# A change to a kernel

A Trainium2 kernel in Tile. Each change is traced through the code before it is run; then its result is given, and at the end why.

## The inputs

From the reference program:

~~~python
kernel_name = 'mk_conv_seq_d2_conv_nhwc256_1bb9ec'
~~~

The reference program's inputs, by name, type and shape:

~~~text
x: float32 [4, 64, 64, 256]
L0_conv_Wq: float32 [256, 32]
L0_conv_bq: float32 [32]
L0_conv_Wk: float32 [256, 32]
L0_conv_bk: float32 [32]
L0_conv_Wv: float32 [256, 256]
L0_conv_bv: float32 [256]
L0_conv_gamma: float32 []
L1_conv_w_perc: float32 [768, 1, 3, 3]
L1_conv_b_perc: float32 [768]
L1_conv_w_up1: float32 [512, 768, 1, 1]
L1_conv_b_up1: float32 [512]
L1_conv_w_up2: float32 [256, 512, 1, 1]
L1_conv_b_up2: float32 [256]
L1_conv_w_qkv: float32 [768, 256]
L1_conv_b_qkv: float32 [768]
~~~

## The kernel

This version passes the check below. Parts that the changes do not touch are left out, as marked.

~~~python
from contextlib import ExitStack
from itertools import chain
import concourse.bass as bass
import concourse.tile as tile
from concourse import mybir
from concourse.masks import make_identity
from concourse._compat import with_exitstack
F32 = mybir.dt.float32
AF = mybir.ActivationFunctionType
ALU = mybir.AluOpType
AX = mybir.AxisListType
PSUM = bass.MemoryType.PSUM
P = 128
B, H, W, C = 4, 64, 64, 256
N = H * W
CQK = C // 8
CH = C // P
HP, WP = H + 2, W + 2
NB = 512
RB = NB // W
NBLK = N // NB
NT = N // P
TPB = NB // P
TAPS = 9
KR, KW = 4, W // 2
HALO = KR // 2
QR, QW = KR + 2, KW + 1
UP = KR // 2 + 1
MULT = 3
NPC = MULT * CH
HID = 2 * C
NHC = HID // P
NEG = -1.0e30
GRP = P // CQK
NG = NT // GRP
# ... lines 36 to 41 stand in the diff
def attention_then_perception_kernel(
    ctx: ExitStack,
    tc: tile.TileContext,
# ... lines 45 to 48 left out
    b_v: bass.AP,
# ... lines 50 to 60 left out
):
    nc = tc.nc
    const = ctx.enter_context(tc.tile_pool(name="const", bufs=1))
    def loaded(src, name, shape=None, queue=None):
        t = const.tile(list(shape or src.shape), F32, tag=name, name=name)
        (queue or nc.sync).dma_start(out=t, in_=src)
        return t
# ... lines 68 to 70 left out
    def unshifted():
        fctx = ExitStack()
        pool = fctx.enter_context(tc.tile_pool(name="fast", bufs=1))
# ... lines 74 to 76 left out
        def tile_of(shape, tag, name, bufs=1):
            return pool.tile(shape, F32, tag=tag, name=name, bufs=bufs)
        def bank(tag, name):
            return psum.tile([P, NB], F32, tag=tag, name=name, bufs=2)
        turns = ["m"]
# ... lines 82 to 93 stand in the diff
        wv = loaded(w_v, "wv", queue=nc.scalar)
# ... lines 95 to 101 stand in the diff
                out=bqk2[r * CQK : (r + 1) * CQK, :], in_=b_qk[:, r % 2 : r % 2 + 1]
            )
        renew(2)
        renew(3)
        nc.gpsimd.memset(ones, 1.0)
# ... lines 107 to 113 stand in the diff
            m = near[r * KW : (r + 1) * KW]
            for half in range(2):
                for sign in (1, -1):
# ... lines 117 to 124 left out
        ident = tile_of([P, NB], "lsum", "ident")[:, :P]
# ... lines 126 to 128 left out
        for q in range(0, P, SQ):
            part = fold[q : q + SQ].rearrange("p (j r) -> p j r", r=SQ)
            nc.gpsimd.affine_select(
                out=part, in_=part, compare_op=ALU.not_equal, fill=1.0,
                base=0, pattern=[[0, P // SQ], [-1, SQ]], channel_multiplier=1,
            )
        def watch(values):
            n = values.free_size()
            for i in range(0, n, C):
                at = watched[:, : min(C, n - i)]
                nc.gpsimd.tensor_tensor(at, at, values[:, i : min(n, i + C)], ALU.add)
        queries, keys, values, staged = {}, {}, {}, {}
        packed = tc.dram_tile([CQK, B * N], F32, name="packed")
        def fetch(s):
            b, g = divmod(s, NBLK)
            if 2 <= s < NBLK:
                if s == 2:
                    both = tile_of([P, NHC, NB], "hid", "xc_2_3")
                    staged[2], staged[3] = both[:, :CH], both[:, CH:]
                elif s == NBLK - 1:
                    t = tile_of([P, CH, UP + RB, W], "lq", f"xc_{s}")
                    staged[s] = t[:, :, UP:, :].rearrange("p c h w -> p c (h w)")
                elif s > 3:
                    t = tile_of([P, CH, 2, HALO + RB, KW], "h", f"xc_{s}", 3)
                    staged[s] = t.rearrange("p c a h w -> p (c a h w)")[:, : CH * NB].rearrange(
                        "p (c n) -> p c n", c=CH
                    )
# ... lines 156 to 170 stand in the diff
                for r in range(2):
                    nc.tensor.matmul(
                        ps[2 * r * CQK : 2 * (r + 1) * CQK, :],
# ... lines 174 to 176 left out
            st = tile_of([P, NB], "st", f"st_{s}")
            nc.scalar.activation(st, ps, AF.Identity, bias=bqk2)
            if s == 0:
                queries[0] = tile_of([P, NB], "qa", "qa_0", 2)
                for j in range(GRP):
                    nc.sync.dma_start(
                        out=queries[0][j * CQK : (j + 1) * CQK, :], in_=st[:CQK, :]
# ... lines 184 to 190 stand in the diff
                        out=keys[s + r][j * CQK : (j + 1) * CQK, :],
                        in_=st[at + CQK : at + 2 * CQK, bass.ts(j, P)],
                    )
                if s + r:
                    nc.sync.dma_start(
                        out=packed[:, bass.ts(s + r, NB)], in_=st[at : at + CQK, :]
                    )
        def project_v(s, pair, tag="m"):
            xc = staged[s]
            if pair == 0:
                values[s] = tile_of([P, TPB, C], "v", f"v_{s}", NBLK + 1)
            ps = bank(tag, f"v_{s}_{pair}")
            for i in range(2):
                for kin in range(CH):
                    nc.tensor.matmul(
                        ps[:, i * C : (i + 1) * C],
# ... lines 207 to 217 stand in the diff
            return [lambda: project_v(s, 0), lambda: project_v(s, 1)] + pair
        def spread_queries(s):
            queries[s] = tile_of([P, NB], "qa", f"qa_{s}", 2)
            for j in range(GRP):
                nc.sync.dma_start(
                    out=queries[s][j * CQK : (j + 1) * CQK, :],
                    in_=packed[:, bass.ts(s, NB)],
                )
        energies, weights, sums, accs, lsums, lrdens = {}, {}, {}, {}, {}, {}
        parts_, inverses, turneds = {}, {}, {}
        DIRECT = NSLOT - LAG_HID - 1
        def energy(s, G):
            e = epsum.tile([P, GRP, NB], F32, tag="e", name=f"e_{s}_{G}", bufs=1)
            key = keys[s - s % NBLK + G]
            for j in range(GRP):
                rows = slice(j * CQK, (j + 1) * CQK)
                nc.tensor.matmul(
                    e[:, j, :], lhsT=key[rows, :], rhs=queries[s][rows, :],
# ... lines 236 to 238 left out
        def weight(s, G, half):
            p = tile_of([P, 2, NB], "p", f"p_{s}_{G}_{half}", 3)
# ... lines 241 to 255 left out
        def add_up(s, G, half):
            p = weights[s, G, half]
            if G == 0 and half == 0:
                sums[s] = tile_of([P, 2, NB], "den", f"den_{s}")
                nc.vector.tensor_copy(sums[s], p)
                return
            den = sums[s]
            nc.vector.tensor_tensor(den, den, p, ALU.add)
            if G == NG - 1 and half == 1:
                nc.vector.tensor_tensor(den[:, 0, :], den[:, 0, :], den[:, 1, :], ALU.add)
# ... lines 266 to 270 left out
        def partial_sums(s):
            a = shared(s)
            parts_[s] = tile_of([P, 2, NJ], "parts", f"parts_{s}")
            turneds[s] = tile_of([P, CH, NB], "xc", f"turned_{s}", 2)
            todo = [sums[s][:, 0, :]] + ([] if a is None else [lsums.pop(a)])
            for i, t in enumerate(todo):
                nc.vector.transpose(turneds[s][:, i, :], t)
                nc.vector.tensor_reduce(
                    parts_[s][:, i, :], squares(turneds[s][:, i, :]), axis=AX.X, op=ALU.add
                )
            watch(parts_[s][:, : len(todo), :].rearrange("p i j -> p (i j)"))
        def on_all(values, turned, out):
            nc.vector.tensor_copy(
                squares(turned), values.unsqueeze(2).to_broadcast([P, NJ, SQ])
# ... lines 285 to 291 stand in the diff
            given = parts_.pop(s).rearrange("p i j -> p (i j)")[:, :n]
            nc.tensor.matmul(ps, lhsT=fold, rhs=given, start=True, stop=True)
# ... lines 294 to 304 stand in the diff
                    nc.vector.scalar_tensor_tensor(
# ... lines 306 to 348 stand in the diff
                        acc, win, AF.Identity, bias=bperc[:, half, j : j + 1], scale=wt
# ... lines 350 to 372 stand in the diff
            ps = job_bank(f"hid_{s}_{d}")
            for i in range(NPC):
                nc.tensor.matmul(
                    ps, lhsT=wup1[:, i, bass.ts(d, P)], rhs=percs[s][i],
                    start=(i == 0), stop=(i == NPC - 1),
                )
            nc.scalar.activation(hids[s][:, d, :], ps, AF.Gelu, bias=bup1[:, d : d + 1])
        def below(s):
            hs[s] = tile_of([P, CH, 2, HALO + RB, KW], "h", f"h_{s}", 3)
            if s == 0:
                nc.vector.memset(hs[s][:, :, :, :HALO, :], 0.0)
            else:
                nc.scalar.copy(hs[s][:, :, :, :HALO, :], hs[s - 1][:, :, :, RB:, :])
            if s == NSLOT:
                nc.vector.memset(hs[s][:, :, :, HALO : 2 * HALO, :], 0.0)
# ... lines 388 to 394 stand in the diff
            for d in range(NHC):
                nc.tensor.matmul(
                    ps, lhsT=wup2[:, d, bass.ts(c, P)], rhs=hids[s][:, d, :],
                    start=(d == 0), stop=(d == NHC - 1),
                )
            for half in range(2):
                cols = slice(half * KW, (half + 1) * KW)
                nc.vector.scalar_tensor_tensor(
# ... lines 403 to 409 stand in the diff
        wg = pool.tile([P, CH, C], F32, tag="wg", name="wg")
        small = pool.tile([P, 2 * CH + 1], F32, tag="small", name="small")
# ... lines 412 to 424 stand in the diff
                        nc.tensor.transpose(
                            ps[:, d * C + kin * P : d * C + (kin + 1) * P],
                            w[:, kin, bass.ts(d, P)], ident,
                        )
                nc.vector.tensor_copy(t, ps.rearrange("p (d c) -> p d c", c=C))
                turned.append(t)
                yield
            wq, wk = turned
            ps = job_bank("wg")
            for kin in range(CH):
                for d in range(CH):
                    nc.tensor.matmul(
                        ps[:, kin * C : (kin + 1) * C],
                        lhsT=wq[:, d, bass.ts(kin, P)], rhs=wk[:, d, :],
# ... lines 439 to 441 left out
            yield
            ps = job_bank("small")
            nc.vector.memset(small, 0.0)
            bq, bk = blqk[:, :CH], blqk[:, CH:]
            for at, (w, b) in enumerate(((wk, bq), (wq, bk))):
                for i in range(CH):
                    for d in range(CH):
                        nc.tensor.matmul(
                            ps[:, 2 * at + i : 2 * at + i + 1],
                            lhsT=w[:, d, bass.ts(i, P)], rhs=b[:, d : d + 1],
# ... lines 452 to 461 left out
        def guide(s, i):
# ... lines 463 to 473 left out
            nc.scalar.activation(
                guides[0][:, i, UP:, :].rearrange("p h w -> p (h w)"), ps, AF.Identity,
                bias=bg[:, i : i + 1],
# ... lines 477 to 483 left out
        def border(s):
# ... lines 485 to 487 left out
            parts = [
# ... lines 489 to 491 left out
            if row is not None:
                parts.append((slice(n_side, n_side + W), lambda h: h[:, row]))
            for to, of in parts:
                for kin in range(CH):
                    nc.tensor.matmul(
                        ps[0:1, to], lhsT=wc[:, kin : kin + 1], rhs=of(pixels(s, kin)),
                        start=(kin == 0), stop=(kin == CH - 1),
                    )
            n = parts[-1][0].stop
            one = pad[0:1, :]
            nc.scalar.activation(one[:, :n], ps[0:1, :n], AF.Exp, bias=bc, scale=-(C**-0.5))
            nc.gpsimd.tensor_scalar(one[:, :n], one[:, :n], 3.0, None, ALU.mult)
            if row is not None:
                ends = one[:, n_side : n : W - 1]
                nc.gpsimd.tensor_scalar(ends, ends, 2.0 / 3.0, None, ALU.mult)
        def keys_of(s, t, half, kin):
            return hs[s][:, kin, half, t * KR : (t + 1) * KR, :].rearrange("p h w -> p (h w)")
        def local_values(s, t):
            ps = job_bank(f"lv_{s}_{t}")
# ... lines 511 to 516 left out
                    )
            for half in range(2):
                if s < NSLOT - 2:
# ... lines 520 to 526 stand in the diff
                if s >= NSLOT - 1:
                    square = tile_of([P, 2, NB], "den", f"lv_{s}_{t}_{half}_2")[:, 0, :C]
                    nc.gpsimd.tensor_tensor(square, lv, lv, ALU.mult)
                    watch(square)
        def pieces(s):
            return (
                ((s, 0), slice(0, 3), slice(3, 6)),
                ((s, 1), slice(1, 7), slice(0, 6)),
                ((s + 1, 0), slice(5, 8), slice(0, 3)),
            )
        def columns(half):
            return slice(half * (KW - 1), half * (KW - 1) + QW)
        def scores(s, half):
            g = s % NBLK
            ps = job_bank(f"s_{s}_{half}")
            tiles, rows, top = (2, QR, 0) if s < NSLOT else (1, UP, RB)
            n = tiles * rows * QW
            for t in range(tiles):
                for kin in range(CH):
                    nc.tensor.matmul(
                        ps[:, t * QR * QW : t * QR * QW + rows * QW].rearrange(
# ... lines 548 to 550 left out
                        rhs=guides[0][:, kin, top + t * KR : top + t * KR + rows, columns(half)],
                        start=(kin == 0), stop=(kin == CH - 1),
                    )
            if s < NSLOT - 2:
# ... lines 555 to 561 stand in the diff
                if s == NSLOT:
                    p = late[s][:, half * C : half * C + QR * QW]
            near_ws[s, half] = p.rearrange("p (t h w) -> p t h w", h=QR, w=QW)
            nc.scalar.activation(p[:, :n], ps[:, :n], AF.Exp, scale=C**-0.5)
            engine = nc.vector if s >= NSLOT - 2 else nc.gpsimd
            pv = p[:, :n].rearrange("p (t n) -> p t n", t=tiles)
            mask = near[:, half, :rows, :].rearrange("p h w -> p (h w)")
            engine.tensor_tensor(
                pv, pv, mask.unsqueeze(1).to_broadcast([P, tiles, rows * QW]), ALU.mult
            )
            if g == 0:
                nc.gpsimd.memset(p[P // 2 :, : UP * QW], 0.0)
                if s < NSLOT:
# ... lines 575 to 577 left out
        def local_sum(s):
            t = tile_of([P, NB], "lsum", f"lsum_{s}")
            tv = t.rearrange("p (h w) -> p h w", w=W)
            nc.gpsimd.memset(t, 0.0)
            for half in range(2):
                for (block, t_), rows, of in pieces(s):
                    to = tv[:, rows, columns(half)]
                    nc.gpsimd.tensor_tensor(to, to, near_ws[block, half][:, t_, of, :], ALU.add)
            one = t[0:1, :].rearrange("p (h w) -> p h w", w=W)
            edge = one[:, :, 0 : W : W - 1]
            nc.gpsimd.tensor_tensor(edge, edge, pad_side[0:1], ALU.add)
            row = edge_row(s)
            if row is not None:
                nc.gpsimd.tensor_tensor(one[:, row, :], one[:, row, :], pad_line[0:1], ALU.add)
            lsums[s] = t
        def local_total(s):
            ps = bank("acc", f"ld_{s}") if s >= DIRECT else job_bank(f"ld_{s}")
            totals[s] = ps
            if s < DIRECT:
                nc.tensor.matmul(ps, lhsT=ones, rhs=lsums.pop(s), start=True, stop=True)
                return
            pv = ps.rearrange("p (h w) -> p h w", w=W)
            todo = [
                (pv[:, rows, columns(half)], near_ws[block, half][:, t, of, :])
                for half in range(2) for (block, t), rows, of in pieces(s)
            ]
            todo.append((pv[:, :, 0 : W : W - 1], pad_side))
            if edge_row(s) is not None:
                todo.append((pv[:, edge_row(s), :], pad_line))
            for i, (to, p) in enumerate(todo):
                nc.tensor.matmul(
                    to, lhsT=ones, rhs=p, start=(i == 0), stop=(i == len(todo) - 1),
                    skip_group_check=True,
                )
        def local_reciprocal(s):
            inverse = tile_of([P, 2, NJ], "inverse", f"linverse_{s}")[:, 0, :]
# ... lines 614 to 620 stand in the diff
            b, g = divmod(s, NBLK)
            ps = job_bank(f"lo_{s}_{c}")
            pv = ps.rearrange("p (h w) -> p h w", w=W)
            todo = [(half, *piece) for half in range(2) for piece in pieces(s)]
            for i, (half, (block, t), rows, of) in enumerate(todo):
                nc.tensor.matmul(
                    pv[:, rows, columns(half)],
                    lhsT=lvs[block, t, half][:, bass.ts(c, P)],
# ... lines 629 to 635 stand in the diff
            engine, res = nc.gpsimd, o
            if s >= DIRECT and s != NSLOT - 2:
                if c == 0:
                    results[s] = tile_of([P, CH, NB], "xc", f"res_{s}", 2)
                engine, res = nc.vector, results[s][:, c, :]
            ov, rv = (t.rearrange("p (h a w) -> p h a w", a=2, w=KW) for t in (o, res))
            engine.tensor_tensor(rv, ov, pixels(s, c), ALU.add)
            nc.sync.dma_start(out=out[b, :, c, bass.ts(g, NB)], in_=res)
        def job(f, s, *args, n=NSLOT):
            return [lambda: f(s, *args)] if 0 <= s < n else []
        fetch(0)
        fetch(1)
# ... lines 648 to 655 stand in the diff
            project_v(1, i)
        project_qk(2)
        energy(0, 0)
        weight(0, 0, 0)
        weight(0, 0, 1)
# ... lines 661 to 666 stand in the diff
            fetch(s)
            fetch(s + 1)
            project_qk(s)
        early_jobs = [lambda: early(4), *projections(3), lambda: early(6)]
        early_jobs += [*projections(4)[:2], *projections(5), *projections(6)[:2], *projections(7)]
# ... lines 672 to 687 stand in the diff
            nxt = []
            if g == NBLK - 1 and b + 1 < B:
                nxt = [projections(slot + 1 + i) for i in range(NBLK)]
                for i in range(2):
# ... lines 692 to 711 stand in the diff
                ]
                conv = chain(conv, perceive(slot - 1, upper))
                n_steps += NPC * (TAPS - 1 + 3)
            for point in range(points):
                G, half = divmod(point, 2)
                after = slot + (G + 1) // NG, (G + 1) % NG
                if half == 0:
                    if G == NG // 2 and slot + 1 < NSLOT:
                        spread_queries(slot + 1)
                    if G == NG // 2:
                        for do in job(border, k - 1):
                            do()
                    if after[0] < NSLOT:
                        energy(*after)
                if after[0] < NSLOT:
                    weight(*after, half)
                for do in jobs[point]:
                    do()
                product(slot, G, half)
                if point == 0:
                    add_up(slot, 0, 0)
                if point < points - 1:
# ... lines 734 to 740 stand in the diff
                    next(combine)
                    blqk = loaded(b_lqk, "blqk")
                    wperc = loaded(w_perc, "wperc")
                    bperc = loaded(b_perc, "bperc")
# ... lines 745 to 750 stand in the diff
                if nxt and half == 1:
                    for do in nxt[G]:
                        do()
                    if slot and G + 2 < NBLK:
                        fetch(slot + 1 + G + 2)
            for _ in conv:
                pass
            if slot < NSLOT - 1:
                next(finish(slot))
# ... lines 760 to 764 left out
        last = NSLOT - 1
        conv = perceive(last, whole)
        def run(*jobs):
            for f, s, *args, steps in jobs:
                f(s, *args)
                for _ in range(steps):
                    next(conv, None)
        finishing = finish(last, ((0, 1), (1, RB)))
        next(finishing)
        run((guide, last - 2, 0, 0), (guide, last - 2, 1, 0))
        for _ in perceive(last - 1, lower):
            pass
        next(finishing)
        run(
            (scores, last - 2, 0, 0), (scores, last - 2, 1, 0),
            (hidden, last - 1, 0, 6), (hidden, last - 1, 1, 6), (hidden, last - 1, 2, 6),
            (local_total, last - 3, 0), (border, last - 2, 0), (hidden, last - 1, 3, 6),
            (update, last - 1, 0, 4), (update, last - 1, 1, 4), (local_values, last - 1, 0, 2),
            (guide, last - 1, 0, 2), (local_values, last - 1, 1, 2), (guide, last - 1, 1, 2),
            (scores, last - 1, 0, 2), (scores, last - 1, 1, 2), (local_total, last - 2, 0),
            (border, last - 1, 0),
        )
        for _ in conv:
            pass
        next(finishing)
        run(
            (hidden, last, 0, 0), (local_reciprocal, last - 3, 0), (hidden, last, 1, 0),
            (local_product, last - 3, 0, 0), (local_product, last - 3, 1, 0),
            (local_reciprocal, last - 2, 0), (hidden, last, 2, 0),
            (local_product, last - 2, 0, 0), (hidden, last, 3, 0), (local_product, last - 2, 1, 0),
            (update, last, 0, 0), (update, last, 1, 0), (below, NSLOT, 0),
            (local_values, last, 0, 0), (guide, last, 0, 0), (local_values, last, 1, 0),
            (guide, last, 1, 0), (local_values, NSLOT, 0, 0),
            (scores, last, 0, 0), (scores, last, 1, 0), (local_total, last - 1, 0),
            (local_reciprocal, last - 1, 0), (border, last, 0), (scores, NSLOT, 0, 0),
            (scores, NSLOT, 1, 0), (local_product, last - 1, 0, 0),
            (local_product, last - 1, 1, 0), (local_total, last, 0), (local_reciprocal, last, 0),
            (local_product, last, 0, 0), (local_product, last, 1, 0),
        )
        good = tile_of([P, 3], "good", "good")
        nc.vector.tensor_reduce(good[:, 0:1], watched, axis=AX.X, op=ALU.add)
        nc.vector.tensor_scalar(good[:, 1:2], good[:, 0:1], -WATCH_MAX, None, ALU.is_ge)
        nc.vector.scalar_tensor_tensor(
            good[:, 2:3], good[:, 0:1], WATCH_MAX, good[:, 1:2], ALU.is_le, ALU.mult
        )
        ps = bank("m", "good_sum")
# ... lines 811 to 817 stand in the diff
        xpool = sctx.enter_context(tc.tile_pool(name="x", bufs=2))
        ps_acc = sctx.enter_context(tc.tile_pool(name="ps_acc", bufs=4, space=PSUM))
# ... lines 820 to 823 left out
        def load_x(b):
            t = xpool.tile([P, CH, HP * WP], F32, tag="xp", name=f"xps_{b}")
            nc.sync.dma_start(out=t, in_=x[b])
# ... lines 827 to 832 stand in the diff
        nc.scalar.dma_start(out=bqk, in_=b_qk)
        ident = own.tile([P, P], F32, tag="ident", name="ident")
        make_identity(nc, ident)
        zrow = own.tile([P, WP], F32, tag="zrow", name="zrow")
        nc.gpsimd.memset(zrow, 0.0)
        mask = own.tile([P, 4, WP], F32, tag="mask", name="mask")
        nc.gpsimd.memset(mask, 0.0)
        for half in range(2):
            m = mask[half * W : (half + 1) * W]
            nc.gpsimd.affine_select(
                out=m, in_=m, compare_op=ALU.is_ge, fill=NEG,
                base=0, pattern=[[0, 4], [1, WP]], channel_multiplier=-1,
            )
            nc.gpsimd.affine_select(
                out=m, in_=m, compare_op=ALU.is_ge, fill=NEG,
                base=2, pattern=[[0, 4], [-1, WP]], channel_multiplier=1,
            )
            nc.gpsimd.memset(m[:, half, :], NEG)
        def layer0_shifted(b, xp, pool, ppool):
            xv = xp.rearrange("p c (h w) -> p c h w", w=WP)
            def tokens(kin, row, rows):
                return xv[:, kin, 1 + row : 1 + row + rows, 1 : 1 + W]
            qa = pool.tile([CQK + 1, N], F32, tag="qa", name=f"qas_{b}")
            ka = pool.tile([CQK + 1, N], F32, tag="ka", name=f"kas_{b}")
            v = pool.tile([P, NT, C], F32, tag="v", name=f"vs_{b}")
            nc.gpsimd.memset(ka[CQK : CQK + 1, :], 1.0)
            for g in range(NBLK):
                cols = bass.ts(g, NB)
                xc = ppool.tile([P, CH, NB], F32, tag="xc", name=f"xcs_{b}_{g}", bufs=2)
# ... lines 862 to 916 left out
            for g in range(NBLK):
# ... lines 918 to 942 left out
                rden = ppool.tile([P, NB], F32, tag="rden", name=f"rdens_{b}_{g}", bufs=1)
                nc.vector.reciprocal(rden, dps)
                for c in range(CH):
# ... lines 946 to 949 left out
                    dst = tokens(c, g * RB, RB)
# ... lines 951 to 953 left out
        def layer1_shifted(b, xp, pool):
            xv = xp.rearrange("p c (h w) -> p c h w", w=WP)
            hs, qs, ks, vbs, vas = {}, {}, {}, {}, {}
            def pointwise(k):
                perc = pool.tile([P, NPC, NB], F32, tag="perc", name=f"percs_{b}_{k}", bufs=2)
                for i in range(NPC):
                    half, j = divmod(i, MULT)
                    acc = perc[:, i, :].rearrange("p (h w) -> p h w", w=W)
                    for tap in range(TAPS):
                        dy, dx = divmod(tap, 3)
                        win = xv[:, half, k * RB + dy : k * RB + dy + RB, dx : dx + W]
# ... lines 965 to 973 left out
                hid = pool.tile([P, NHC, NB], F32, tag="hid", name=f"hids_{b}_{k}", bufs=2)
# ... lines 975 to 998 left out
            def project(k):
# ... lines 1000 to 1004 left out
                for i in range(2 * CH):
# ... lines 1006 to 1011 left out
                    if i < CH:
                        dst, src = q[:, i, :], ps
                    else:
                        dst = kk[:, i - CH, :, 1 : 1 + W]
# ... lines 1016 to 1049 left out
            def local_attention(k):
                va, vb, q = outer_values(k), vbs[k], qs[k]
                oT = [bank(ps_acc, "acc", f"oTs_{b}_{k}_{c}") for c in range(CH)]
                for t in range(TPB):
                    r = k * RB + 2 * t
                    s = bank(ps_m, "m", f"ss_{b}_{k}_{t}")
                    for slot, row, rows in ((0, r + 2, 1), (1, r - 1, 1), (2, r, 2)):
                        dst = s[:, slot * WP : (slot + rows) * WP]
                        lhsT = q[:, :, bass.ts(t, P)]
                        if not 0 <= row < H:
                            nc.tensor.matmul(
                                dst, lhsT=lhsT[:, 0, :], rhs=zrow, start=True, stop=True
                            )
                            continue
                        blk, at = divmod(row, RB)
                        for kin in range(CH):
                            nc.tensor.matmul(
                                dst, lhsT=lhsT[:, kin, :],
# ... lines 1068 to 1082 left out
                    rden = pool.tile([P, 1], F32, tag="rd1", name=f"rd1s_{b}_{k}_{t}", bufs=2)
# ... lines 1084 to 1094 left out
                    nc.scalar.copy(pTs.rearrange("p u n -> p (u n)"), pT[:, : 2 * P])
                    for c in range(CH):
                        for u, vals in ((0, va), (1, vb)):
                            nc.tensor.matmul(
                                oT[c][:, bass.ts(t, P)],
                                lhsT=vals[:, t, bass.ts(c, P)], rhs=pTs[:, u, :],
# ... lines 1101 to 1103 left out
                for c in range(CH):
                    nc.vector.tensor_tensor(o[:, c, :], oT[c], hs[k][:, c, :], ALU.add)
                nc.sync.dma_start(out=out[b, :, :, bass.ts(k, NB)], in_=o)
            for k in range(NBLK + 1):
                if k < NBLK:
# ... lines 1109 to 1113 left out
        for b in range(B):
            xp = xp_next
# ... lines 1116 to 1119 left out
            ) as ppool:
                layer0_shifted(b, xp, pool, ppool)
            with tc.tile_pool(name=f"l1_{b}", bufs=2) as pool:
# ... lines 1123 to 1129 stand in the diff
    import numpy as np
    import concourse.bacc as bacc
    from concourse.bass_utils import run_bass_kernel_spmd as run
# ... lines 1133 to 1135 left out
    xp = np.zeros((B, P, CH, HP, WP), a["x"].dtype)
    xp[:, :, :, 1 : 1 + H, 1 : 1 + W] = a["x"].reshape(B, H, W, CH, P).transpose(0, 4, 3, 1, 2)
    b_qkv = a["L1_conv_b_qkv"]
    laid = {
        "x": xp.reshape(B, P, CH, HP * WP),
# ... lines 1141 to 1143 left out
        "b_v": a["L0_conv_bv"].reshape(1, C),
        "gamma": a["L0_conv_gamma"].reshape(1, 1),
        "w_perc": a["L1_conv_w_perc"].reshape(CH, P, MULT, TAPS).transpose(1, 0, 2, 3),
        "b_perc": a["L1_conv_b_perc"].reshape(CH, P, MULT).transpose(1, 0, 2),
        "w_up1": a["L1_conv_w_up1"].reshape(HID, CH, P, MULT).transpose(2, 1, 3, 0).reshape(P, NPC, HID),
# ... lines 1149 to 1163 left out
    args.append(nc.dram_tensor("out_0", (B, P, CH, N), F32, kind="ExternalOutput").ap())
# ... lines 1165 to 1169 left out
~~~

## The check

Each version is built for the chip and then run in the instruction-level simulator with its race detector on. The run must end, and the outputs must be finite and agree with the reference within bounds. A version can fail by a data race, a semaphore race, a deadlock, NaN or inf, wrong values, a read of memory that it has not written, or a refusal by the build. The simulator fills memory that was never written with NaN and refuses most reads of bytes that still belong to an earlier tile. Tile gives a tile its slot at its first write; tiles of one tag take their slots in the order in which the code first writes them, while other ready work may be reordered; a deadlock over slots is found when the kernel is built. The race detector takes semaphore waits and drains, with what follows from them, as order. Queue order serves between TensorE's matmuls and transposes, except in the row-tile case below; on another engine it does not order a compute instruction's write after an earlier compute instruction's read, whatever the distance. It also counts as data races, when nothing orders them, two engines on one PSUM bank and 32-partition quadrant, reads included; two matmuls from different row tiles of one tiling mode into one bank and quadrant; and two Pool instructions in which different Q7 cores both read or both write the same 16 partitions, the cores being counted from each operand's start partition. A wait on an engine's compute instruction covers its earlier compute instructions. Most reads of SBUF or PSUM bytes last written under another tensor's name are refused, padding included.

## Change 1, to the kernel above

~~~diff
--- before.py
+++ after.py
@@ -36,6 +36,7 @@
 SQ = 32
 NJ = NB // SQ
 NSLOT = B * NBLK
+RING = 4
 WATCH_MAX = 1.0e22
 LAG_PERC, LAG_HID, LAG_ATT = 2, 3, 5
 @with_exitstack
@@ -82,12 +83,15 @@
         def job_bank(name):
             turns.append(turns.pop(0))
             return bank("m", name) if turns[-1] == "m" else turns[-1](name)
-        xp = pool.tile([P, CH, HP * WP], F32, tag="xp", name="xp")
+        RP = RING * RB + 2
+        xp = pool.tile([P, CH, RP * WP], F32, tag="xp", name="xp")
         xv = xp.rearrange("p c (h w) -> p c h w", w=WP)
+        def ring(slot):
+            return 1 + slot % RING * RB
         def renew(slot, cs=slice(0, CH)):
             b, g = divmod(slot, NBLK)
-            at = slice((1 + g * RB) * WP, (1 + (g + 1) * RB) * WP)
-            nc.sync.dma_start(out=xp[:, cs, at], in_=x[b, :, cs, at])
+            to, of = (slice(r * WP, (r + RB) * WP) for r in (ring(slot), 1 + g * RB))
+            nc.sync.dma_start(out=xp[:, cs, to], in_=x[b, :, cs, of])
         wqk = pool.tile([P, CH, 2, CQK], F32, tag="wqk", name="wqk")
         nc.scalar.dma_start(out=wqk, in_=w_qk)
         renew(0, slice(0, 1))
@@ -95,7 +99,6 @@
         renew(0, slice(1, 2))
         renew(1, slice(0, 1))
         renew(1, slice(1, 2))
-        bv = loaded(b_v.partition_broadcast(P), "bv", [P, C], nc.scalar)
         bqk2 = pool.tile([P, 1], F32, tag="bqk2", name="bqk2")
         for r in range(4):
             nc.scalar.dma_start(
@@ -107,7 +110,7 @@
         nc.gpsimd.memset(watched, 0.0)
         for c in range(CH):
             nc.gpsimd.memset(xp[:, c, 0:WP], 0.0)
-            nc.gpsimd.memset(xp[:, c, (HP - 1) * WP :], 0.0)
+            nc.gpsimd.memset(xp[:, c, (RP - 1) * WP :], 0.0)
         near = pool.tile([P, 2, QR, QW], F32, tag="near", name="near")
         nc.gpsimd.memset(near, 1.0)
         for r in range(KR):
@@ -156,15 +159,15 @@
             else:
                 staged[s] = tile_of([P, CH, NB], "xc", f"xc_{s}", 2)
             rows = x[b].rearrange("p c (h w) -> p c h w", w=WP)
-            at = slice(1 + g * RB, 1 + (g + 1) * RB)
+            at, of = (slice(r, r + RB) for r in (1 + g * RB, ring(s)))
             for c in range(CH):
                 to = staged[s][:, c, :].rearrange("p (h w) -> p h w", w=W)
-                if b > 0:
+                if s >= RING:
                     nc.sync.dma_start(out=to, in_=rows[:, c, at, 1 : 1 + W])
                 elif c == 0:
-                    nc.vector.tensor_copy(to, xv[:, c, at, 1 : 1 + W])
+                    nc.vector.tensor_copy(to, xv[:, c, of, 1 : 1 + W])
                 else:
-                    nc.scalar.copy(to, xv[:, c, at, 1 : 1 + W])
+                    nc.scalar.copy(to, xv[:, c, of, 1 : 1 + W])
         def project_qk(s):
             ps = bank("m", f"qk_{s}")
             for kin in range(CH):
@@ -184,7 +187,7 @@
                     )
             for r in range(2):
                 at = 2 * r * CQK
-                keys[s + r] = tile_of([P, P], "ka", f"ka_{s + r}", NBLK + 2)
+                keys[s + r] = tile_of([P, P], "ka", f"ka_{s + r}", NBLK + 1)
                 queue = nc.sync if s + r else nc.scalar
                 for j in range(GRP):
                     queue.dma_start(
@@ -207,11 +210,8 @@
                         lhsT=xc[:, kin, bass.ts(2 * pair + i, P)], rhs=wv[:, kin, :],
                         start=(kin == 0), stop=(kin == CH - 1),
                     )
-            nc.vector.tensor_tensor(
-                values[s][:, 2 * pair : 2 * pair + 2, :],
-                ps.rearrange("p (t c) -> p t c", c=C),
-                bv.unsqueeze(1).to_broadcast([P, 2, C]),
-                ALU.add,
+            nc.scalar.copy(
+                values[s][:, 2 * pair : 2 * pair + 2, :], ps.rearrange("p (t c) -> p t c", c=C)
             )
         def projections(s):
             pair = [lambda: project_qk(s)] if s % 2 == 0 else []
@@ -285,7 +285,6 @@
             )
             nc.vector.transpose(out, turned)
         def finish(s, parts=((0, RB),)):
-            g = s % NBLK
             acc = accs.pop(s)
             n = NJ * (1 if shared(s) is None else 2)
             ps = bank("m", f"dps_{s}")[:, :n]
@@ -294,11 +293,10 @@
             inverse = tile_of([P, 2, NJ], "inverse", f"inverse_{s}")
             inverses[s] = inverse
             nc.vector.reciprocal(inverse.rearrange("p i j -> p (i j)")[:, :n], ps)
-            rden = tile_of([P, NB], "rden", f"rden_{s}", 2)
+            rden = sums.pop(s)[:, 1, :]
             on_all(inverse[:, 0, :], turneds[s][:, 0, :], rden)
             watch(inverse.rearrange("p i j -> p (i j)")[:, :n])
-            sums.pop(s)
-            os = [tile_of([P, NB], "o", f"o_{s}_{c}", 3) for c in range(CH)]
+            os = [tile_of([P, NB], "o", f"o_{s}_{c}", 2) for c in range(CH)]
             for r0, r1 in parts:
                 n = slice(r0 * W, r1 * W)
                 for c, o in enumerate(os):
@@ -306,43 +304,68 @@
                         o[:, n], acc[c][:, n], gam[:, 0:1], rden[:, n], ALU.mult, ALU.mult
                     )
                 for c, o in enumerate(os):
-                    dst = xv[:, c, 1 + g * RB + r0 : 1 + g * RB + r1, 1 : 1 + W]
-                    nc.vector.tensor_tensor(
-                        dst, o[:, n].rearrange("p (h w) -> p h w", w=W), dst, ALU.add
+                    dst = xv[:, c, ring(s) + r0 : ring(s) + r1, 1 : 1 + W]
+                    nc.vector.scalar_tensor_tensor(
+                        dst, o[:, n].rearrange("p (h w) -> p h w", w=W), gbv[:, c : c + 1], dst,
+                        ALU.add, ALU.add,
                     )
                 if len(parts) > 1:
                     yield
+            if s < NSLOT - 1:
+                rim(s)
             for o in os:
                 watch(o)
             yield
+        def rim(s):
+            g = s % NBLK
+            if g == RING - 1:
+                nc.scalar.copy(xv[:, :, 0, :], xv[:, :, RP - 2, :])
+            elif g == NBLK - 1:
+                nc.gpsimd.memset(xv[:, :, 0, :], 0.0)
+            if g == RING:
+                nc.scalar.copy(xv[:, :, RP - 1, :], xv[:, :, 1, :])
+            elif (g == 0 and s > 0) or s == NSLOT - 2:
+                nc.gpsimd.memset(xv[:, :, RP - 1, :], 0.0)
         def local_denominator(s):
             at = s + LAG_ATT - 1
-            lrdens[s] = tile_of([P, NB], "rden", f"lrden_{s}", 2)
+            lrdens[s] = tile_of([P, NB], "rden", f"lrden_{s}")
             on_all(inverses[at][:, 1, :], turneds[at][:, 1, :], lrdens[s])
-        percs, hids, hs = {}, {}, {}
-        NPERC = NPC + 3
+        percs, mixes, hids, hs = {}, {}, {}, {}
+        NPERC = MULT + 1
+        LOWER, MIX3, UPPER, UPPER2, MIX1, MIX2, MIX4 = range(7)
+        def perc_tile(name):
+            return tile_of([P, 7, C], "perc", name, NPERC)
+        thirds = []
+        def late_tile(name):
+            if not thirds:
+                t = perc_tile(name).rearrange("p s n -> p (s n)")
+                thirds[:] = [t[:, i * NB : (i + 1) * NB] for i in range(3)]
+            return thirds.pop(0)
         def spare(name):
             return tile_of([P, TPB, C], "v", name, NBLK + 1).rearrange(
                 "p (a t) c -> p a (t c)", a=2
             )
-        def perceive(s, parts):
-            g = s % NBLK
-            ahead = s >= NSLOT - LAG_PERC
+        def perceive(s, steps):
+            at = ring(s) - 1
             percs.setdefault(s, {})
             def begin(i):
-                if not ahead:
-                    perc = tile_of([P, NB], "perc", f"perc_{s}_{i}", NPERC)
-                else:
+                if s >= NSLOT - LAG_PERC:
                     if i % 2 == 0:
                         percs[s, i] = spare(f"perc_{s}_{i}")
-                    perc = percs[s, i - i % 2][:, i % 2, :]
-                percs[s][i] = perc
+                    percs[s][i] = percs[s, i - i % 2][:, i % 2, :]
+                else:
+                    upper, j = divmod(i, MULT)
+                    if not upper:
+                        mixes[s, j] = perc_tile(f"perc_{s}_{j}")
+                    percs[s][i] = mixes[s, j][:, 2 * upper : 2 * upper + 2, :].rearrange(
+                        "p s n -> p (s n)"
+                    )
                 tap_of(i, 0, 0, RB)
             def tap_of(i, tap, r0, r1):
                 half, j = divmod(i, MULT)
                 dy, dx = divmod(tap, 3)
                 acc = percs[s][i].rearrange("p (h w) -> p h w", w=W)[:, r0:r1, :]
-                win = xv[:, half, g * RB + dy + r0 : g * RB + dy + r1, dx : dx + W]
+                win = xv[:, half, at + dy + r0 : at + dy + r1, dx : dx + W]
                 wt = wperc[:, half, j, tap : tap + 1]
                 if tap == 0:
                     nc.scalar.activation(
@@ -350,23 +373,78 @@
                     )
                 else:
                     nc.vector.scalar_tensor_tensor(acc, win, wt, acc, ALU.mult, ALU.add)
-            for i, taps, r0, r1 in parts:
-                if taps[0] == 0:
-                    if i not in percs[s]:
-                        begin(i)
-                    if ahead and i + 1 < NPC:
-                        begin(i + 1)
-                for tap in taps:
-                    if tap > 0:
-                        tap_of(i, tap, r0, r1)
-                        yield
-        whole = [(i, range(TAPS), 0, RB) for i in range(NPC)]
+            for i, tap, *rows in steps:
+                if tap is None:
+                    t = mixes[s, i]
+                    to, a, b, op = rows
+                    nc.vector.tensor_tensor(t[:, to, :], t[:, a, :], t[:, b, :], op)
+                    yield
+                elif tap > 0:
+                    tap_of(i, tap, *rows)
+                    yield
+                elif i not in percs[s]:
+                    begin(i)
+        def by_turns(outputs, taps, r0, r1):
+            return [(i, tap, r0, r1) for tap in taps for i in outputs]
+        MIXED = (
+            (MIX1, MIX3, UPPER2, ALU.add), (MIX3, LOWER, MIX3, ALU.subtract),
+            (MIX2, MIX1, LOWER, ALU.subtract), (MIX4, UPPER, MIX2, ALU.subtract),
+        )
+        mixed = [
+            step for j in range(MULT)
+            for step in by_turns((j, j + MULT), range(TAPS), 0, RB) + [(j, None, *m) for m in MIXED]
+        ]
+        pairs = [(i, i + 1) for i in range(0, NPC, 2)]
+        whole = [step for p in pairs for step in by_turns(p, range(TAPS), 0, RB)]
         LOW = TAPS - 3
         upper = [
-            part for i in range(NPC)
-            for part in ((i, range(LOW), 0, RB), (i, range(LOW, TAPS), 0, RB - 1))
+            step for p in pairs
+            for step in by_turns(p, range(LOW), 0, RB) + by_turns(p, range(LOW, TAPS), 0, RB - 1)
         ]
-        lower = [(i, range(LOW, TAPS), RB - 1, RB) for i in range(NPC)]
+        lower = by_turns(range(NPC), range(LOW, TAPS), RB - 1, RB)
+        wmix = pool.tile([P, 4, MULT, C], F32, tag="wmix", name="wmix")
+        def mix_weights():
+            y = [[wup1[:, i * MULT : (i + 1) * MULT, bass.ts(j, C)] for j in range(2)] for i in range(2)]
+            for to, a, b in (
+                (0, y[0][1], y[0][0]), (1, y[1][1], wmix[:, 0]), (2, y[1][1], y[0][1]),
+                (3, y[1][0], wmix[:, 1]),
+            ):
+                nc.gpsimd.tensor_tensor(wmix[:, to], a, b, ALU.subtract)
+        def hidden_part(s, d, part):
+            if d == 0 and part == 0:
+                hids[s] = tile_of([P, NHC, NB], "hid", f"hid_{s}")
+            q = hids[s].rearrange("p d (a n) -> p (d a) n", a=2)
+            q11, q21, q12, q22 = 2 * d, 2 * d + 1, 2 * d + 4, 2 * d + 5
+            y11, y21 = (lambda j, u=u: wup1[:, u + j, bass.ts(d, P)] for u in (0, MULT))
+            y22 = lambda j: wup1[:, MULT + j, bass.ts(d + 2, P)]
+            t1, t2, t3, t4 = (lambda j, i=i: wmix[:, i, j, bass.ts(d, P)] for i in range(4))
+            def products(name, *todo):
+                ps = job_bank(f"hid_{s}_{d}_{name}")
+                for n, (w, kind) in enumerate(todo):
+                    for j in range(MULT):
+                        nc.tensor.matmul(
+                            ps[:, n * C : (n + 1) * C], lhsT=w(j), rhs=mixes[s, j][:, kind, :],
+                            start=(j == 0), stop=(j == MULT - 1),
+                        )
+                return ps.rearrange("p (a n) -> p a n", a=2)
+            def add(to, a, b):
+                nc.vector.tensor_tensor(to, a, b, ALU.add)
+            def twice(t):
+                return t.unsqueeze(1).to_broadcast([P, 2, C])
+            if part == 0:
+                nc.scalar.copy(q[:, q22, :], products("a", (y11, LOWER))[:, 0, :])
+                bc = products("bc", (y21, UPPER), (t2, MIX2))
+                add(q[:, q11 : q22 + 1 : q22 - q11, :], bc, twice(q[:, q22, :]))
+            else:
+                de = products("de", (t3, MIX3), (t1, MIX1))
+                both = q[:, q21 : q12 + 1 : q12 - q21, :]
+                add(both, de, twice(q[:, q22, :]))
+                add(q[:, q22, :], q[:, q21, :], de[:, 1, :])
+                add(both, products("gf", (t4, UPPER2), (y22, MIX4)), both)
+                for i in (d, d + 2):
+                    nc.scalar.activation(
+                        hids[s][:, i, :], hids[s][:, i, :], AF.Gelu, bias=bup1[:, i : i + 1]
+                    )
         def hidden(s, d):
             if d == 0:
                 hids[s] = tile_of([P, NHC, NB], "hid", f"hid_{s}")
@@ -388,7 +466,6 @@
         def pixels(s, c):
             return hs[s][:, c, :, HALO:, :].rearrange("p a h w -> p h a w")
         def update(s, c):
-            g = s % NBLK
             if c == 0:
                 below(s)
             ps = job_bank(f"dx_{s}_{c}")
@@ -403,7 +480,7 @@
                     hs[s][:, c, half, HALO:, :],
                     ps.rearrange("p (h w) -> p h w", w=W)[:, :, cols],
                     bup2[:, c : c + 1],
-                    xv[:, c, 1 + g * RB : 1 + (g + 1) * RB, 1 + cols.start : 1 + cols.stop],
+                    xv[:, c, ring(s) : ring(s) + RB, 1 + cols.start : 1 + cols.stop],
                     ALU.add, ALU.add,
                 )
         guides, lvs, near_ws, late, results, totals = [], {}, {}, {}, {}, {}
@@ -412,13 +489,16 @@
         bg, wc, bc = small[:, :CH], small[:, CH : 2 * CH], small[0:1, 2 * CH :]
         def combine_steps():
             names, ws, turned = ("wq", "wk"), [], []
+            ins, outs = (
+                perc_tile(f"wqk_{name}").rearrange("p s n -> p (s n)") for name in ("in", "turned")
+            )
             for i, name in enumerate(names):
-                w = tile_of([P, CH, C], "perc", f"{name}_in", NPERC)
+                w = ins[:, i * NB : (i + 1) * NB].rearrange("p (k c) -> p k c", c=C)
                 nc.sync.dma_start(out=w, in_=w_qkv[:, :, i * C : (i + 1) * C])
                 ws.append(w)
             yield
-            for name, w in zip(names, ws):
-                t = tile_of([P, CH, C], "perc", f"{name}_turned", NPERC)
+            for i, (name, w) in enumerate(zip(names, ws)):
+                t = outs[:, i * NB : (i + 1) * NB].rearrange("p (k c) -> p k c", c=C)
                 ps = job_bank(f"{name}_turning")
                 for d in range(CH):
                     for kin in range(CH):
@@ -520,7 +600,7 @@
                     lvs[s, t, half] = tile_of([P, C], "lv", f"lv_{s}_{t}_{half}", 8)
                 else:
                     if not half:
-                        late[s, t] = tile_of([P, NB], "perc", f"lv_{s}_{t}", NPERC)
+                        late[s, t] = late_tile(f"lv_{s}_{t}")
                     lvs[s, t, half] = late[s, t][:, half * C : (half + 1) * C]
                 lv = lvs[s, t, half]
                 nc.vector.tensor_tensor(lv, ps[:, half * C : (half + 1) * C], blv, ALU.add)
@@ -555,7 +635,7 @@
                 p = tile_of([P, 2 * QR * QW], f"lp{half}", f"lp_{s}_{half}", 2)
             else:
                 if s < NSLOT:
-                    late[s] = tile_of([P, NB], "perc", f"lp_{s}_{half}", NPERC)
+                    late[s] = late_tile(f"lp_{s}_{half}")
                 elif not half:
                     late[s] = tile_of([P, NB], "lsum", f"lp_{s}")
                 p = late[s][:, : 2 * QR * QW]
@@ -614,7 +694,7 @@
             turned = tile_of([P, NB], "st", f"lturned_{s}")
             nc.vector.transpose(turned, totals.pop(s))
             nc.vector.reciprocal(inverse, squares(turned)[:, :, 0])
-            lrdens[s] = tile_of([P, NB], "rden", f"lrden_{s}", 2)
+            lrdens[s] = tile_of([P, NB], "rden", f"lrden_{s}")
             on_all(inverse, turned, lrdens[s])
             watch(inverse)
         def local_product(s, c):
@@ -629,7 +709,7 @@
                     rhs=near_ws[block, half][:, t, of, :],
                     start=(i == 0), stop=(i == len(todo) - 1), skip_group_check=True,
                 )
-            o = tile_of([P, NB], "o", f"lo_{s}_{c}", 3)
+            o = tile_of([P, NB], "o", f"lo_{s}_{c}", 2)
             nc.vector.tensor_tensor(o, ps, lrdens[s], ALU.mult)
             if s < NSLOT - 1:
                 watch(o)
@@ -648,8 +728,6 @@
         project_v(0, 0, "acc")
         project_qk(0)
         project_v(0, 1, "acc")
-        for i in range(4, NBLK):
-            renew(i)
         fetch(2)
         fetch(3)
         for i in range(2):
@@ -661,6 +739,8 @@
         for i in range(2):
             project_v(2, i)
         gam = loaded(gamma.partition_broadcast(P), "gam", [P, 1])
+        gbv = loaded(b_v.rearrange("o (c p) -> p (o c)", p=P), "gbv")
+        nc.vector.tensor_scalar(gbv, gbv, gam[:, 0:1], None, ALU.mult)
         wlv = pool.tile([P, CH, C], F32, tag="wlv", name="wlv")
         combine = combine_steps()
         def early(s):
@@ -672,16 +752,16 @@
         points = 2 * NG
         for slot in range(NSLOT):
             b, g = divmod(slot, NBLK)
-            if b > 0:
+            if slot >= RING:
                 renew(slot)
             k, a = slot - LAG_HID, slot - LAG_ATT
             jobs = [
-                job(hidden, k, 0) + job(hidden, k, 1), job(local_denominator, a),
-                job(hidden, k, 2), job(local_product, a, 0), job(hidden, k, 3),
-                job(local_product, a, 1), job(update, k, 0), job(update, k, 1), [],
+                job(local_values, k - 1, 1) + job(hidden_part, k, 0, 0), job(hidden_part, k, 0, 1),
+                job(hidden_part, k, 1, 0), job(local_denominator, a) + job(hidden_part, k, 1, 1),
+                job(local_product, a, 0), job(local_product, a, 1),
+                job(update, k, 0), job(update, k, 1), [],
                 job(guide, k, 0), job(guide, k, 1), job(scores, k, 0),
-                job(scores, k, 1) + job(local_sum, k - 1), job(local_values, k, 0),
-                job(local_values, k, 1), [],
+                job(scores, k, 1) + job(local_sum, k - 1), job(local_values, k, 0), [], [],
             ]
             if slot in (1, 2):
                 jobs[0] = [lambda: next(combine)] * 2
@@ -692,20 +772,22 @@
                     fetch(slot + 1 + i)
             if slot == 0:
                 nxt = [early_jobs[2 * i : 2 * i + 2] for i in range(NG)]
-            conv = perceive(slot - LAG_PERC, whole) if slot >= LAG_PERC else iter(())
-            n_steps, stepped = NPC * (TAPS - 1), 0
+            conv = perceive(slot - LAG_PERC, mixed) if slot >= LAG_PERC else iter(())
+            n_mixed = NPC * (TAPS - 1) + MULT * len(MIXED)
+            n_steps, stepped = n_mixed, 0
             if slot == NSLOT - 1:
                 jobs = [
-                    job(hidden, k, 0) + job(hidden, k, 1), job(local_denominator, a),
-                    job(hidden, k, 2), job(local_product, a, 0) + job(hidden, k, 3),
+                    job(local_values, k - 1, 1) + job(hidden_part, k, 0, 0),
+                    job(local_denominator, a) + job(hidden_part, k, 0, 1),
+                    job(hidden_part, k, 1, 0), job(hidden_part, k, 1, 1) + job(local_product, a, 0),
                     job(update, k, 0), job(update, k, 1) + job(local_product, a, 1),
                     job(local_values, k, 0) + job(guide, k, 0),
                     job(local_values, k, 1) + job(guide, k, 1),
-                    job(scores, k, 0) + job(hidden, k + 1, 0),
-                    job(scores, k, 1) + job(local_sum, k - 1) + job(hidden, k + 1, 1),
-                    job(hidden, k + 1, 2) + job(local_total, a + 1)
-                    + job(local_reciprocal, a + 1),
-                    job(hidden, k + 1, 3), job(update, k + 1, 0) + job(border, k),
+                    job(scores, k, 0) + job(hidden_part, k + 1, 0, 0),
+                    job(scores, k, 1) + job(local_sum, k - 1) + job(hidden_part, k + 1, 0, 1),
+                    job(local_total, a + 1) + job(local_reciprocal, a + 1)
+                    + job(hidden_part, k + 1, 1, 0),
+                    job(hidden_part, k + 1, 1, 1), job(update, k + 1, 0) + job(border, k),
                     job(local_product, a + 1, 0) + job(update, k + 1, 1),
                     job(local_product, a + 1, 1) + job(local_values, k + 1, 0),
                     job(local_values, k + 1, 1),
@@ -734,7 +816,10 @@
                     add_up(slot, *divmod(point + 1, 2))
                 else:
                     partial_sums(slot)
-                while stepped < min(n_steps, -(-(point + 1) * n_steps // (points - 2))):
+                to = min(n_steps, -(-(point + 1) * n_steps // (points - 2)))
+                if point < 3:
+                    to = min(to, n_mixed // MULT)
+                while stepped < to:
                     next(conv, None)
                     stepped += 1
                 if slot == 0 and point == NG:
@@ -745,6 +830,7 @@
                     wup1 = loaded(w_up1, "wup1")
                     bup1 = loaded(b_up1, "bup1")
                     wup2 = loaded(w_up2, "wup2")
+                    mix_weights()
                     bup2 = loaded(b_up2, "bup2")
                     nc.sync.dma_start(out=wlv, in_=w_qkv[:, :, 2 * C :])
                     blv = loaded(b_lv.partition_broadcast(P), "blv", [P, C])
@@ -811,7 +897,7 @@
         nc.tensor.matmul(ps[:, :1], lhsT=ones, rhs=good[:, 2:3], start=True, stop=True)
         nc.vector.tensor_scalar(bad, ps[:, :1], P - 0.5, None, ALU.is_lt)
         fctx.close()
-        return wv, bv, gam, wperc, bperc, wup1, bup1, wup2, bup2, blqk, blv
+        return wv, gam, wperc, bperc, wup1, bup1, wup2, bup2, blqk, blv
     def shifted():
         sctx = ExitStack()
         own = sctx.enter_context(tc.tile_pool(name="own", bufs=1))
@@ -827,6 +913,8 @@
             return t
         wqk = own.tile([P, CH, 2, CQK], F32, tag="wqk", name="wqk")
         nc.scalar.dma_start(out=wqk, in_=w_qk)
+        bv = own.tile([P, C], F32, tag="bv", name="bv")
+        nc.scalar.dma_start(out=bv, in_=b_v.partition_broadcast(P))
         wqkv = own.tile([P, CH, 3 * C], F32, tag="wqkv", name="wqkv")
         nc.scalar.dma_start(out=wqkv, in_=w_qkv)
         bqk = own.tile([CQK, 2], F32, tag="bqk", name="bqk")
@@ -1123,7 +1211,7 @@
                 layer1_shifted(b, xp, pool)
         sctx.close()
     with tc.manual_schedule():
-        wv, bv, gam, wperc, bperc, wup1, bup1, wup2, bup2, blqk, blv = unshifted()
+        wv, gam, wperc, bperc, wup1, bup1, wup2, bup2, blqk, blv = unshifted()
     with tc.If(nc.values_load(bad[0:1, 0:1]) > 0):
         shifted()
 def kernel(**inputs):
~~~

### Trace

1. The diff, hunk by hunk.
- `RING = 4`. `xp` shrinks to `RP = 34` rows, with `ring(slot)` and `renew` remapped.
- `bv` leaves `unshifted`. The row `RP - 1` is cleared instead of `HP - 1`.
- `fetch` reads the ring for `s < RING` and DRAM otherwise. Tag "ka" goes from 10 to 9 slots.
- `project_v` evacuates with a scalar copy. `finish` puts `rden` in `den`, "o" drops to 2 slots, `gbv` is added, and `rim` is new.
- Tag "rden" drops to 1 slot. "perc" becomes four `[P, 7, C]` tiles. `mixes`, `wmix` and `hidden_part` are new.
- `combine_steps` and `late_tile` take sub-views of "perc" tiles.
- Job tables: `local_values(k - 1, 1)` moves to point 0 and `local_denominator` moves from index 1 to index 3. Step pacing changes.
- `bv` reappears in `shifted`.

2. Does `renew(slot)` overwrite rows still needed? It writes `ring(slot)`, the rows of slot-4. In that slot `perceive(slot - 2)` reads from the last row of slot-3 to the first row of slot-1, and `update(slot - 3)` reads slot-3. Slot 7 writes rows 25..32, while perceive(5) reads rows 8..17. Nothing overlaps.

3. Are the rim rows right? `finish(3)` copies row 32 to row 0 for block 4, whose convolution runs in slot 6; block 0 used row 0 in slot 2. `finish(4)` copies row 1 to row 33 for block 3, run in slot 5. `finish(8)` clears row 33 before perceive(7) in slot 9, and `finish(7)` clears row 0 before perceive(8). At the end `s == NSLOT - 2` clears row 33 for block 31. Closed.

4. Is the bias still right? Softmax weights sum to 1, so gamma·(attn + bv) equals gamma·attn + gamma·bv. `gbv` is `[P, 2]`, loaded and scaled before slot 0's `finish`. `bv` in `shifted` is loaded into `own`. Closed.

5. Do seven products give the hidden layer? Take X11=LOWER, X12=MIX3 as first written, X21=UPPER, X22=UPPER2. Then MIX1=X12+X22, MIX3=X11−X12, MIX2=X12+X22−X11, MIX4=X21−MIX2. Weights: t1=A21−A11, t2=A22−t1, t3=A22−A21, t4=A12−t2. With u=A11X11+t2·MIX2:
- q11=A11X11+A12X21.
- q22=u+t3·MIX3+t1·MIX1, which expands to A21X12+A22X22.
- q21=u+t3·MIX3+t4·X22, which is A11X12+A12X22.
- q12=u+t1·MIX1+A22·MIX4, which is A21X11+A22X21.

For d=1 the slice `2:8:5` gives blocks 2 and 7, inside 8. Every add has one PSUM input. The values hold.

6. Do four "perc" slots suffice? Each output triple holds three. In points 0 to 2 the cap `n_mixed // MULT` = 20 keeps `begin` of j=1 out, since 16 taps and 4 mixes make 20 yields. `hidden_part(k, 1, 1)` at point 3 runs before that point's steps, so the old triple is released. In slot 31, 72 steps have run before point 8, so block 29's 60 are done when `hidden_part(k + 1, 0, 0)` reads them. `late_tile` is called nine times, which is three tiles. Closed.

7. "ka" with 9 slots: in slot 7, `energy(7, 1)` is issued at point 0, so keys 0 and 1 are free before `project_qk(8)` at point 1 writes two tiles. Six old plus two new fit. "lv" with 8: at point 0, six live tiles plus two. "rden" with 1: each `lrden` is consumed by both `local_product` calls before the next one is written. These close.

8. "xc" has 2 slots and now meets a later reader. In `partial_sums(6)`, `turneds[s] = tile_of([P, CH, NB], "xc", ...)` takes one slot. `local_denominator(a)` uses `turneds[at]` with `at = s + LAG_ATT - 1`; in slot 7, a=2 and at=6. So `turned_6` is held until that job has run, because `on_all` writes and transposes `turneds[6][:, 1, :]`.

9. What else wants "xc" in slot 7? There g=7 and b+1<B, so before the points `fetch(slot + 1 + i)` runs for 8 and 9. Both take the `else` branch with tag "xc", 2 slots. `xc_8` gets the free slot; `xc_9` must wait until `turned_6` is released.

10. When is `xc_9` needed? `nxt[0]` is `projections(8)`, run when `half == 1` and G=0, at point 1. It includes `project_qk(8)`, which fills `keys[s + r]` for r=0 and 1. Its matmul operand lines are left out, but its loop `for r in range(2)` and the pairing `fetch(s)`, `fetch(s + 1)`, `project_qk(s)` show that it takes both blocks 8 and 9. So TensorE waits at point 1 for the DMAs of `xc_9`.

11. When is `turned_6` released? The old table had `job(local_denominator, a)` at index 1, and `do in jobs[point]` precedes `nxt[G]`, so it came before the projection. The new table puts it at index 3: index 0 is `local_values` with `hidden_part(k,0,0)`, 1 is `(k,0,1)`, 2 is `(k,1,0)`, 3 is `local_denominator`. Its `on_all` is on VectorE, after point 2's VectorE work.

12. Does point 2's VectorE work need TensorE? `hidden_part(4, 1, 0)` issues the products "a" and "bc", then `add(q[...], bc, ...)` on VectorE. Those matmuls stand behind `project_qk(8)` on TensorE, and the Trainium skill's TensorE page says matmuls start and complete in program order. VectorE is strict FIFO by the same page, so the copy of `local_denominator` stands behind that `add`.

13. The ring of waits: the `xc_9` DMA waits for `turned_6`; that waits for `on_all` at point 3; that stands behind VectorE's `add` at point 2; that waits for matmuls behind `project_qk(8)`; that waits for `xc_9`. Could reordering lift `on_all`? The section is built under `tc.manual_schedule()`, so the written order is what counts. The last slot's table keeps `local_denominator` at index 1, but it has no fetches.

14. Weighing: ring rows, rim, the seven products and the smaller tags all hold. The wait over the two "xc" slots in slot 7 does not depend on timing, and slots 15 and 23 repeat it. The forecast is a deadlock over slots, found at the build.

Verdict before the run: it deadlocks (chance of passing: 6 in 100).

### Result

The version deadlocked.

~~~text
DeadlockException: Deadlock detected!
Tile xc_9_2673 (needed by I-2674, InstDMACopy from kernel.py::166) is waiting for a slot of tag 'xc' of pool 'fast' (bufs=2); all of that tag's slots are held by turned_6_2646, xc_8_2670.
If the tiles on a line above must be live at the same time, raise bufs= for their tag or give some of them another tag.
  line 1253, in kernel: with tile.TileContext(nc) as tc:
~~~

## Trying a fix

Step 13 found it. Waiting tile `xc_9_2673`, needed by I-2674, lacks a slot: `turned_6_2646` and `xc_8_2670` hold both of tag 'xc'. The moved `local_denominator` entry set it off. It must precede `nxt[0]`; index 1, its former place, suffices without another slot.

~~~diff
--- before.py
+++ after.py
@@ -757,6 +757,7 @@
             k, a = slot - LAG_HID, slot - LAG_ATT
             jobs = [
-                job(local_values, k - 1, 1) + job(hidden_part, k, 0, 0), job(hidden_part, k, 0, 1),
-                job(hidden_part, k, 1, 0), job(local_denominator, a) + job(hidden_part, k, 1, 1),
+                job(local_values, k - 1, 1) + job(hidden_part, k, 0, 0),
+                job(local_denominator, a) + job(hidden_part, k, 0, 1),
+                job(hidden_part, k, 1, 0), job(hidden_part, k, 1, 1),
                 job(local_product, a, 0), job(local_product, a, 1),
                 job(update, k, 0), job(update, k, 1), [],
~~~

At point 1 `on_all` now runs before `projections(8)`, and the VectorE work ahead of it needs only earlier matmuls, so `turned_6` is released and `xc_9` can load. Slots 15 and 23 follow. The single "rden" slot is free, since both `local_product` calls of the previous slot come at its points 4 and 5. No space is added. The remaining risk is a second fault that the build stop hid, such as a race over ring rows or "perc". Chance of passing: 88 in 100.

The patched version passed the check.

The run confirms that the build now orders every tile of "xc", and that nothing else in the change fails the check; the patched version was not run on a chip. The patch cures the fault with no slot or wait added by hand. It gives up only the later place of `local_denominator`, after `hidden_part(k, 1, 0)`. The try says that the job must precede `nxt[0]`, which is more than the cycle of step 13 asks: that cycle runs through the VectorE `add` of `hidden_part(4, 1, 0)` at point 2, and it is broken wherever `on_all` stands ahead of that `add`. A place between the two was not tried. A third "xc" slot, at a cost in space, was not tried either, and nothing printed shows that the space is there.

## Why change 1 failed

The rule that decides the case is that a tile waits until a slot of its tag is free, and it comes from the message. Before the change, `job(local_denominator, a)` stood at index 1 of `jobs`, and `for do in jobs[point]` runs before `nxt[G]`. So the last use of the older tile came in the written order before the projection that needs the newer one, and two slots were enough.

On a chip. The build stops while the instructions are being ordered, so no program exists and nothing reaches a chip.

The trace in hindsight. The forecast of a deadlock was right, and steps 8, 9, 11, 12 and 13 decided it. Step 10 infers from the printed loop and the pairing of the fetches, since the operand lines are left out, that the projection reads both blocks. The message confirms that `xc_9` waits, not which reader closes the cycle; the pass of the patched version, in which this job alone moved, fits that reading. The same pass settles, for the check, the doubts about rim rows, products and the smaller tags, and slots 15 and 23 are built in it too.

To carry over. When a change moves a job in a hand-ordered schedule, list the tiles whose last use is in that job. For each, count the slots of its tag to find the later tile that must take the slot it frees; here that was `xc_9`, since `xc_8` had a free slot. Then check that the job, at its new place, does not wait, directly or through the queues of the engines, for work that needs that later tile.
